# A change to a kernel

A Trainium2 kernel in raw Bass. Each change is traced through the code before it is run; then its result is given, and at the end why.

## The inputs

The reference program's inputs, by name, type and shape:

~~~text
x: float32 [64, 128, 512]
adj: float32 [64, 128, 128]
L0_gnn_n2e_q_w: float32 [512, 512]
L0_gnn_n2e_q_b: float32 [512]
L0_gnn_n2e_k_w: float32 [512, 512]
L0_gnn_n2e_k_b: float32 [512]
L0_gnn_n2e_v_w: float32 [512, 512]
L0_gnn_n2e_v_b: float32 [512]
L0_gnn_e2n_q_w: float32 [512, 512]
L0_gnn_e2n_q_b: float32 [512]
L0_gnn_e2n_k_w: float32 [512, 512]
L0_gnn_e2n_k_b: float32 [512]
L0_gnn_e2n_v_w: float32 [512, 512]
L0_gnn_e2n_v_b: float32 [512]
L0_gnn_norm1_g: float32 [512]
L0_gnn_norm1_b: float32 [512]
L0_gnn_norm2_g: float32 [512]
L0_gnn_norm2_b: float32 [512]
L0_gnn_norm3_g: float32 [512]
L0_gnn_norm3_b: float32 [512]
L0_gnn_ffn_w1: float32 [2048, 512]
L0_gnn_ffn_b1: float32 [2048]
L0_gnn_ffn_w2: float32 [512, 2048]
L0_gnn_ffn_b2: float32 [512]
~~~

## The kernel

This version passes the check below. Parts that the changes do not touch are left out, as marked.

~~~python
from contextlib import ExitStack
import concourse.bass as bass
from concourse import mybir
P = 128
D = 512
C = D // P
B = 64
T = B * P
GB = 4
GT = GB * P
NG = B // GB
H = 8
# ... lines 13 to 25 left out
PROJ = GB + 2 * C
VALUE_PLACE = (0, 1, 2, 5)
# ... lines 28 to 32 left out
def wait(engine, semaphore, value):
    if isinstance(value, int) and value <= 0:
        return
    engine.wait_ge(semaphore, value)
# ... lines 37 to 46 left out
def over_groups(engine, body, start=0):
    body(start, 0)
    body(start + 1, 1)
    with engine.Fori(start // 2 + 1, (start + NG) // 2 - 1) as i:
        body(2 * i, 0)
        body(2 * i + 1, 1)
    body(start + NG - 2, 0)
    body(start + NG - 1, 1)
def row(vector):
    return vector.rearrange("(a d) -> a d", a=1).to_broadcast([P, D])
class Shared:
    def __init__(self, nc, ctx):
# ... lines 59 to 63 left out
        self.weight_lo = {w: sb(f"weight_{w}_lo", [P, C, D], F32R) for w in "vkq"}
# ... lines 65 to 77 left out
        self.feed_forward = {n: sb(f"ffn_{n}", shape) for n, shape in {"bias_1": [P, FC], **NORM_TILES}.items()}
# ... lines 79 to 83 left out
class FeedForwardWeights:
    def __init__(self, nc, ctx, m, w1, w2):
        with ExitStack() as reused:
            def sb(n, shape, dtype=F32R):
                return reused.enter_context(nc.sbuf_tensor(n, shape, dtype))
# ... lines 89 to 93 left out
            self.hidden_hi = sb("hidden_hi", [P, 2, GT])
            self.hidden_lo = sb("hidden_lo", [P, 2, GT])
            others = [block_of(n) for n in ("w1_2", "w2_2", "w1_3", "w2_3")]
        first, second, third = ((m.weight_hi[w], m.weight_lo[w]) for w in "vkq")
        self.w1 = [first, third, others[0], others[2]]
        self.w2 = [second, second_2, others[1], others[3]]
        w1_view = w1.rearrange("(c p) n -> p c n", p=P)
        w2_view = w2.rearrange("(c p) n -> p c n", p=P)
        self.pieces = []
        for n in range(FC // 4):
            for k in range(0, C, 2):
                self.pieces.append((w1_view[:, k:k + 2, n * D:(n + 1) * D], *(w[:, k:k + 2, :] for w in self.w1[n])))
            for k in range(0, 4, 2):
                self.pieces.append((w2_view[:, 4 * n + k:4 * n + k + 2, :], *(w[:, k:k + 2, :] for w in self.w2[n])))
        self.arrived = [ctx.enter_context(nc.semaphore(f"ffn_weights_in{i}")) for i in range(2)]
        self.hi_ready, self.ready = (ctx.enter_context(nc.semaphore(f"ffn_weight_{n}")) for n in ("hi_ready", "ready"))
        self.nc = nc
    def load(self, sp, n):
        wait(sp, self.ready, n - 1)
        half = self.raw[:, 2 * (n % 2):2 * (n % 2) + 2, :]
        sp.dma_start(half, self.pieces[n][0]).then_inc(self.arrived[n % 2], 16)
    def high(self, act, n):
        act.wait_ge(self.arrived[n % 2], 16 * (n // 2 + 1))
        half = self.raw[:, 2 * (n % 2):2 * (n % 2) + 2, :]
        self.nc.scalar.copy(self.pieces[n][1], half).then_inc(self.hi_ready, 1)
    def low(self, dve, n):
        _, hi, lo = self.pieces[n]
        dve.wait_ge(self.hi_ready, n + 1)
        half = self.raw[:, 2 * (n % 2):2 * (n % 2) + 2, :]
# ... lines 123 to 128 stand in the diff
        return isinstance(group, int) and group == last_group
    def opens(group):
        return isinstance(group, int) and group % NG == 0 and group < last_group
    def over_passes(engine, body):
        for n in range(2):
            def neighbours(group, parity):
                if isinstance(group, int):
                    body(group, parity, (group - 1) // NG, n, (group + 1) // NG)
                else:
                    body(group, parity, n, n, n)
            over_groups(engine, neighbours, n * NG)
        body(last_group, 0, 1, None, None)
    def sb(n, shape, dtype, where):
        return where.enter_context(nc.sbuf_tensor(f"att_{n}", shape, dtype))
    def sem(n):
        return ctx.enter_context(nc.semaphore(f"att_{n}"))
    def bank(n):
        return ctx.enter_context(nc.psum_tensor(f"att_{n}", [P, 512], F32))
    wh, wl, source_raw, source_hi, source_lo = m.weight_hi, m.weight_lo, m.source_raw, m.source_hi, m.source_lo
    bias_v, gain_row, shift_row, normed, turned, half = m.bias_row, m.gain_row, m.shift_row, m.normed, m.turned, m.half
    proj_bank, score_bank, pt_bank = m.proj_bank, m.score_bank, m.pt_bank
    out_bank, turn_bank = bank("out"), bank("turn")
    small = m.attention
    identity, minus_max, row_sum, row_inverse = (small[n] for n in ("identity", "minus_max", "row_sum", "row_inverse"))
    bias_q, bias_k = ([small[f"bias_{w}{n}"] for n in range(2)] for w in "qk")
    pool_scratch = m.pool_scratch
    dve_scratch, stats, moments, spread, rstd = (small[n] for n in NORM_TILES)
    with ExitStack() as early:
        weight_raw = {w: sb(f"weight_{w}_raw", [P, C, D], F32, early) for w in "vkq"}
    with ExitStack() as reused:
        query_raw = sb("query_raw", [P, C, GT], F32, reused)
        query_hi = sb("query_hi", [P, C, GT], F32R, reused)
        query_lo = sb("query_lo", [P, C, GT], F32R, reused)
# ... lines 162 to 172 left out
        tokens = sb("tokens", [P, GB, D], F32, reused)
        attended = sb("attended", [P, GB, D], F32, reused)
    weights_in = {w: sem(f"weight_{w}_in") for w in "vkq"}
    constants_in, query_in, adj_in, tokens_in = sem("constants_in"), sem("query_in"), sem("adj_in"), sem("tokens_in")
    source_in, bias_v_in, norm_in = m.source_in, m.bias_row_in, m.norm_in
    weight_hi, weight_lo = sem("weight_hi"), sem("weight_lo")
    zeroed = sem("zeroed")
    source_hi_ready, source_ready = m.source_hi_ready, m.source_ready
    query_hi_ready, query_ready = sem("query_hi_ready"), sem("query_ready")
    key_half_ready = sem("key_half_ready")
    projected, proj_hi_ready, proj_split = sem("projected"), sem("proj_hi_ready"), sem("proj_split")
# ... lines 184 to 188 left out
    biased, summed, stats_ready, moments_ready = sem("biased"), sem("summed"), sem("stats_ready"), sem("moments_ready")
# ... lines 190 to 196 left out
    residual_view = residual.rearrange("(b p) d -> p b d", p=P)
    out_view = [p["out_features"].rearrange("(c p) t -> p c t", p=P) for p in passes]
    out_tokens_view = passes[1]["out_tokens"].rearrange("(b p) d -> p b d", p=P)
    @block.sync
    def _(sp):
        def weight_in(n, w):
            sp.dma_start(weight_raw[w][:], passes[n]["w" + w].rearrange("(c p) n -> p c n", p=P)).then_inc(weights_in[w], 16)
        def value_bias_in(n):
            sp.dma_start(bias_v[:], row(passes[n]["bv"])).then_inc(bias_v_in, 16)
        def norm_rows_in(n):
            for tile, data in ((gain_row[:], row(passes[n]["gain"])), (shift_row[:], row(passes[n]["shift"]))):
                sp.dma_start(tile, data).then_inc(norm_in, 16)
        sp.dma_start(source_raw[:], source_view[0][:, :, 0:GT]).then_inc(source_in, 16)
        weight_in(0, "v")
        for tile, data in ((identity[:], identity_in), (bias_q[0][:], passes[0]["bq"]), (bias_k[0][:], passes[0]["bk"]),
                           (bias_q[1][:], passes[1]["bq"]), (bias_k[1][:], passes[1]["bk"])):
            sp.dma_start(tile, data).then_inc(constants_in, 16)
        sp.dma_start(adj[:], passes[0]["adjacency"][:, 0:GB, :]).then_inc(adj_in, 16)
        weight_in(0, "k")
        weight_in(0, "q")
        value_bias_in(0)
        norm_rows_in(0)
        def body(g, parity, before, own, after):
            if not ends(g):
                following = g + 1 - after * NG
                wait(sp, source_ready, C * g + C)
                if after >= 1:
                    for s in turned_out:
                        sp.wait_ge(s, 32 * ((after - 1) * NG + following + 1))
                sp.dma_start(source_raw[:], source_view[after][:, :, bass.ds(following * GT, GT)]).then_inc(source_in, 16)
# ... lines 227 to 243 stand in the diff
                    feed_forward.load(sp, n)
            if starts(g):
                sp.wait_ge(weight_lo, 3 * C)
                for w in "vkq":
                    weight_in(1, w)
            else:
                last = g - 1 - before * NG
                for b in range(GB):
                    wait(sp, turned_copied, GB * (g - 1) + b + 1)
                    sp.dma_start(out_view[before][:, :, bass.ds(last * GT + b * P, P)], turned[:, b % 2]).then_inc(turned_out[b % 2], 16)
                if before == 1:
                    wait(sp, shifted, GB * g)
                    sp.dma_start(out_tokens_view[:, bass.ds(last * GB, GB), :], normed[:]).then_inc(tokens_out, 16)
            if isinstance(g, int) and g == NG - 1:
                sp.wait_ge(biased, GB * NG)
                value_bias_in(1)
            if isinstance(g, int) and g == NG:
                sp.wait_ge(shifted, GB * NG)
                norm_rows_in(1)
        over_passes(sp, body)
    def store_last(sp, b):
        sp.wait_ge(turned_copied, GB * (last_group - 1) + b + 1)
        sp.dma_start(out_view[1][:, :, (NG - 1) * GT + b * P:(NG - 1) * GT + (b + 1) * P], turned[:, b % 2]).then_inc(turned_out[b % 2], 16)
    def store_last_tokens(sp):
        sp.wait_ge(shifted, GB * last_group)
        sp.dma_start(out_tokens_view[:, (NG - 1) * GB:NG * GB, :], normed[:]).then_inc(tokens_out, 16)
        sp.wait_ge(turned_ready, GB * last_group)
        sp.wait_ge(tokens_out, 16 * NG)
    def copy_turned(act, g, b):
        act.wait_ge(turned_ready, GB * g + b + 1)
        wait(act, turned_out[b % 2], 16 * (2 * g + b // 2))
        nc.scalar.copy(turned[:, b % 2], turn_bank[:].rearrange("p (c t) -> p c t", c=C)).then_inc(turned_copied, 1)
    @block.scalar
    def _(act):
# ... lines 278 to 286 stand in the diff
        act.wait_ge(constants_in, 5 * 16)
        act.wait_ge(zeroed, 6)
        def value_high(g, parity, b):
            n = VALUE_PLACE[b]
            act.wait_ge(projected, PROJ * g + n + 1)
            nc.scalar.copy(v_part[parity][0][:, b, :], proj_bank[n % 2][:]).then_inc(proj_hi_ready, 1)
        def key_high(g, own, u):
            n = KEY_PLACE[u]
            act.wait_ge(projected, PROJ * g + n + 1)
            nc.scalar.activation(k_hi[0:HD, 0, :], proj_bank[n % 2][0:HD, :], ACT.Identity,
                                 bias=bias_k[own][0:HD, u:u + 1]).then_inc(key_half_ready, 1)
            nc.scalar.activation(k_hi[HD:P, 1, :], proj_bank[n % 2][HD:P, :], ACT.Identity,
                                 bias=bias_k[own][HD:P, u:u + 1]).then_inc(proj_hi_ready, 1)
        def query_high(g, own, u):
            n = QUERY_PLACE[u]
            act.wait_ge(projected, PROJ * g + n + 1)
            nc.scalar.activation(q_hi[:], proj_bank[n % 2][:], ACT.Identity, bias=bias_q[own][:, u:u + 1]).then_inc(proj_hi_ready, 1)
        def exponentials(g, u):
            for j in range(UNIT):
                act.wait_ge(masked, UNIT * (C * g + u) + j + 1)
                nc.scalar.activation(probs[:, j, :], probs[:, j, :], ACT.Exp, bias=minus_max[:, j:j + 1], scale=-1.0,
                                     accum_out=row_sum[:, u % 2, j:j + 1]).then_inc(exped, 1)
        def transposed_high(g, u, h):
            act.wait_ge(pt_ready, 2 * (C * g + u) + h + 1)
            nc.scalar.copy(pt_hi[:, 4 * h:4 * h + 4, :], pt_bank[h][:].rearrange("p (j i) -> p j i", j=4)).then_inc(pt_hi_ready, 1)
        def split_queries(g, chunks):
            if chunks[0] == 0:
                act.wait_ge(query_in, 16 * (g - NG) + 16)
                if opens(g):
                    act.wait_ge(weight_lo, 6 * C)
                else:
                    act.wait_ge(projected, PROJ * g)
            for c in chunks:
                nc.scalar.copy(query_hi[:, c, :], query_raw[:, c, :]).then_inc(query_hi_ready, 1)
        def split_source(g, parity, chunks):
            if chunks[0] == 0:
# ... lines 323 to 328 stand in the diff
                    value_high(g, parity, b)
# ... lines 330 to 344 stand in the diff
                    copy_turned(act, g - 1, 0)
                if not ends(g):
                    transposed_high(g, u - 1, 0)
                    key_high(g, own, u)
                    query_high(g, own, u)
                if turning:
                    copy_turned(act, g - 1, 1)
                if not ends(g):
                    transposed_high(g, u - 1, 1)
                if u == 1:
# ... lines 355 to 383 stand in the diff
        nc.gpsimd.tensor_scalar(spread[:], moments[:, :, 1], EPS, None, ALU.add).then_inc(spread_ready, 1)
        pool.wait_ge(spread_ready, g + 1)
        nc.gpsimd.tensor_tensor(rstd[:], spread[:], half[:], ALU.pow).then_inc(rstd_ready, 1)
    def gain_and_shift(pool, g):
        for b in range(GB):
            pool.wait_ge(centred, GB * g + b + 1)
            nc.gpsimd.tensor_tensor(normed[:, b, :], normed[:, b, :], gain_row[:], ALU.mult).then_inc(gained, 1)
            pool.wait_ge(gained, GB * g + b + 1)
            nc.gpsimd.tensor_tensor(normed[:, b, :], normed[:, b, :], shift_row[:], ALU.add).then_inc(shifted, 1)
    @block.gpsimd
    def _(pool):
        nc.gpsimd.memset(half[:], -0.5).then_inc(zeroed, 1)
        nc.gpsimd.memset(pool_scratch[:], 0.0).then_inc(zeroed, 1)
        pool.wait_ge(zeroed, 6)
        def value_low(g, parity, b):
            pool_gate(pool, proj_split, PROJ * g + VALUE_PLACE[b] + 1, pool_scratch)
            nc.gpsimd.tensor_copy(v_part[parity][1][:, b, :], v_rest[:, b % 2, :]).then_inc(v_middle_ready, 1)
            pool.wait_ge(v_middle_ready, GB * g + b + 1)
            nc.gpsimd.tensor_tensor(v_part[parity][2][:, b, :], v_rest[:, b % 2, :], v_part[parity][1][:, b, :],
                                    ALU.subtract).then_inc(values_ready, 1)
        def split_queries(g, chunks):
            for c in chunks:
                pool.wait_ge(query_hi_ready, C * (g - NG) + c + 1)
                nc.gpsimd.tensor_tensor(query_lo[:, c, :], query_raw[:, c, :], query_hi[:, c, :].bitcast(F32),
                                        ALU.subtract).then_inc(query_ready, 1)
        def split_source(g, parity, chunks):
            for c in chunks:
                pool.wait_ge(source_hi_ready, C * g + C + c + 1)
                nc.gpsimd.tensor_tensor(source_lo[1 - parity][:, c, :], source_raw[:, c, :],
                                        source_hi[1 - parity][:, c, :].bitcast(F32), ALU.subtract).then_inc(source_ready, 1)
        def body(g, parity, before, own, after):
            if ends(g):
# ... lines 416 to 423 stand in the diff
            if isinstance(g, int) and g % NG == 1:
                pool.wait_ge(norm_in, 2 * 16 * (g // NG + 1))
            if not starts(g):
                gain_and_shift(pool, g - 1)
            split_source(g, parity, range(2, 4))
            if opens(g):
                pool.wait_ge(bias_v_in, 16 * own + 16)
            pool.wait_ge(tokens_in, 16 * g + 16)
            for b in range(GB):
                nc.gpsimd.tensor_tensor(tokens[:, b, :], tokens[:, b, :], bias_v[:], ALU.add).then_inc(biased, 1)
            if own == 1 and after == 1:
                split_queries(g + 1, range(C))
        over_passes(pool, body)
    def sum_and_stats(dve, g, own, b):
        if b == 0:
            dve.wait_ge(attended_ready, C * g + C)
            if own == 1:
                wait(dve, tokens_out, 16 * (g - NG))
        dve.wait_ge(biased, GB * g + b + 1)
        wait(dve, turned_ready, GB * g)
        nc.vector.tensor_tensor(normed[:, b, :], attended[:, b, :], tokens[:, b, :], ALU.add).then_inc(summed, 1)
        dve.wait_ge(summed, GB * g + b + 1)
        nc.vector.bn_stats(stats[:, b, :], normed[:, b, :]).then_inc(stats_ready, 1)
        gate(dve, stats_ready, GB * g + b + 1, dve_scratch[:, 2 + b:3 + b])
        nc.vector.bn_aggr(moments[:, b, :], stats[:, b, :]).then_inc(moments_ready, 1)
    def centre(dve, g, graphs):
        if graphs[0] == 0:
            dve.wait_ge(rstd_ready, g + 1)
        for b in graphs:
            nc.vector.tensor_scalar(normed[:, b, :], normed[:, b, :], moments[:, b, 0:1], rstd[:, b:b + 1],
                                    ALU.subtract, ALU.mult).then_inc(centred, 1)
    @block.vector
    def _(dve):
        nc.vector.memset(k_hi[HD:P, 0, :].bitcast(F32), 0.0).then_inc(zeroed, 1)
# ... lines 458 to 465 stand in the diff
        for c in range(C):
            dve.wait_ge(source_hi_ready, c + 1)
            nc.vector.tensor_tensor(source_lo[0][:, c, :], source_raw[:, c, :], source_hi[0][:, c, :].bitcast(F32),
                                    ALU.subtract).then_inc(source_ready, 1)
        for w in "vkq":
            weights_low(0, w)
        dve.wait_ge(constants_in, 5 * 16)
        dve.wait_ge(zeroed, 6)
        def value_rest(g, parity, b):
            n = VALUE_PLACE[b]
            dve.wait_ge(proj_hi_ready, PROJ * g + n + 1)
            wait(dve, values_ready, GB * g + b - 1)
            nc.vector.tensor_tensor(v_rest[:, b % 2, :], proj_bank[n % 2][:], v_part[parity][0][:, b, :],
                                    ALU.subtract).then_inc(proj_split, 1)
        def key_low(g, own, u):
            n = KEY_PLACE[u]
            dve.wait_ge(key_half_ready, C * g + u + 1)
            nc.vector.scalar_tensor_tensor(k_lo[0:HD, 0, :], proj_bank[n % 2][0:HD, :], bias_k[own][0:HD, u:u + 1],
                                           k_hi[0:HD, 0, :].bitcast(F32), ALU.add, ALU.subtract)
            dve.wait_ge(proj_hi_ready, PROJ * g + n + 1)
            nc.vector.scalar_tensor_tensor(k_lo[HD:P, 1, :], proj_bank[n % 2][HD:P, :], bias_k[own][HD:P, u:u + 1],
                                           k_hi[HD:P, 1, :].bitcast(F32), ALU.add, ALU.subtract).then_inc(proj_split, 1)
        def query_low(g, own, u):
            n = QUERY_PLACE[u]
            dve.wait_ge(proj_hi_ready, PROJ * g + n + 1)
            nc.vector.scalar_tensor_tensor(q_lo[:], proj_bank[n % 2][:], bias_q[own][:, u:u + 1], q_hi[:].bitcast(F32),
                                           ALU.add, ALU.subtract).then_inc(proj_split, 1)
        def mask_and_maximum(g, u):
            if u == 0:
                dve.wait_ge(mask_ready, g + 1)
            for h in range(2):
                gate(dve, scored, 2 * (C * g + u) + h + 1, dve_scratch[:, h:h + 1])
                for j in range(4):
                    nc.vector.tensor_tensor_reduce(
                        out=probs[:, 4 * h + j, :], in0=score_bank[h][:, j * P:(j + 1) * P],
                        in1=mask[:, 2 * h + j // 2, :], scale=-SCALE, scalar=LARGEST, op0=ALU.add, op1=ALU.min,
                        accum_out=minus_max[:, 4 * h + j:4 * h + j + 1]).then_inc(masked, 1)
        def transposed_low(g, u, h):
            dve.wait_ge(pt_hi_ready, 2 * (C * g + u) + h + 1)
            nc.vector.tensor_tensor(pt_lo[:, 4 * h:4 * h + 4, :], pt_bank[h][:].rearrange("p (j i) -> p j i", j=4),
                                    pt_hi[:, 4 * h:4 * h + 4, :], ALU.subtract).then_inc(pt_split, 1)
        def divide(g, u):
            dve.wait_ge(exped, UNIT * (C * g + u + 1))
            nc.vector.reciprocal(row_inverse[:, u % 2, :], row_sum[:, u % 2, :]).then_inc(inverted, 1)
            dve.wait_ge(inverted, C * g + u + 1)
            dve.wait_ge(weighed, C * g + u + 1)
            nc.vector.tensor_tensor(
                attended[:, :, u * P:(u + 1) * P].rearrange("p b (h d) -> p b h d", h=2),
# ... lines 514 to 524 stand in the diff
                    if not ends(g):
                        dve.wait_ge(adj_in, 16 * g + 16)
                        wait(dve, masked, UNIT * C * g)
                        nc.vector.tensor_scalar(mask[:], adj[:], 0.0, MASKED, ALU.is_le, ALU.mult).then_inc(mask_ready, 1)
# ... lines 529 to 540 stand in the diff
                    if not ends(g):
                        key_low(g, own, 0)
                    if not starts(g):
                        sum_and_stats(dve, g - 1, before, 1)
                    if not ends(g):
                        query_low(g, own, 0)
                    if not starts(g):
                        sum_and_stats(dve, g - 1, before, 2)
# ... lines 549 to 554 stand in the diff
                if not ends(g):
                    transposed_low(g, u - 1, 0)
                    key_low(g, own, u)
                    query_low(g, own, u)
                    transposed_low(g, u - 1, 1)
                if u == 1 and not starts(g):
                    centre(dve, g - 1, range(0, 2))
# ... lines 562 to 582 stand in the diff
        wait(pe, turned_copied, GB * g + b)
        for c in range(C):
            last = nc.tensor.transpose(turn_bank[:, c * P:(c + 1) * P], normed[:, b, c * P:(c + 1) * P], identity[:])
        last.then_inc(turned_ready, 1)
    @block.tensor
    def _(pe):
        def parts(a, b):
            return ((a[0], b[0]), (a[0], b[1]), (a[1], b[0]))
        def project(g, n, products, chunks=range(C)):
            if chunks[0] == 0:
                wait(pe, proj_split, PROJ * g + n - 1)
            for c in chunks:
                for i, (stationary, moving) in enumerate(products(c)):
                    last = nc.tensor.matmul(proj_bank[n % 2][:], stationary, moving, start=(c == 0 and i == 0),
                                            stop=(c == C - 1 and i == 2))
            if chunks[-1] == C - 1:
                last.then_inc(projected, 1)
# ... lines 600 to 610 stand in the diff
            x = [s[parity] for s in (source_hi, source_lo)]
            project(g, KEY_PLACE[u], lambda c: parts([w[:, c, u * P:(u + 1) * P] for w in (wh["k"], wl["k"])],
                                                   [s[:, c, :] for s in x]), chunks)
        def queries(g, parity, own, u):
            if u == 0:
                if own == 1:
                    pe.wait_ge(query_ready, C * (g - NG) + C)
                if opens(g):
                    pe.wait_ge(weight_lo, 3 * C * own + 3 * C)
            x = (query_hi, query_lo) if own == 1 else [s[parity] for s in (source_hi, source_lo)]
            project(g, QUERY_PLACE[u], lambda c: parts([w[:, c, u * P:(u + 1) * P] for w in (wh["q"], wl["q"])],
                                                       [s[:, c, :] for s in x]))
        def scores(g, u):
            if starts(g) and u == 0:
                pe.wait_ge(zeroed, 6)
                pe.wait_ge(constants_in, 5 * 16)
            pe.wait_ge(proj_split, PROJ * g + QUERY_PLACE[u] + 1)
            for h in range(2):
                for i in range(2):
                    b = 2 * h + i
                    products = parts([q[:, b * P:(b + 1) * P] for q in (q_hi, q_lo)],
                                     [k[:, :, b * P:(b + 1) * P] for k in (k_hi, k_lo)])
                    for n, (q, k) in enumerate(products):
                        last = nc.tensor.matmul(
                            score_bank[h][:, 2 * i * P:2 * (i + 1) * P].rearrange("p (s j) -> p s j", s=2), q, k,
                            start=(n == 0), stop=(n == 2))
                last.then_inc(scored, 1)
        def transposes(g, u, h):
            pe.wait_ge(exped, UNIT * (C * g + u) + 4 * (h + 1))
# ... lines 640 to 642 left out
        def weigh(g, parity, u, h):
            if u == 0:
                pe.wait_ge(values_ready, GB * g + 2 * h + 2)
            if h == 0:
                wait(pe, attended_ready, C * g + u)
# ... lines 648 to 658 left out
        def body(g, parity, before, own, after):
            if not ends(g):
# ... lines 661 to 663 left out
            if not ends(g):
# ... lines 665 to 667 left out
            if not ends(g):
# ... lines 669 to 672 left out
            if not ends(g):
# ... lines 674 to 676 left out
            if ends(g):
                return
            for u in range(C):
                turning = u == C - 1 and not starts(g)
                if u > 0 and not ends(g):
# ... lines 682 to 686 left out
                if u > 0 and not ends(g):
# ... lines 688 to 691 left out
                if not ends(g):
# ... lines 693 to 703 left out
    return {
# ... lines 705 to 712 left out
        "banks_free": ((proj_split, PROJ * last_group), (masked, UNIT * C * last_group), (pt_split, 2 * C * last_group)),
        "residual_biased": (biased, GB * last_group),
    }
def feed_forward_pass(nc, ctx, m, block, weights, attention, source, nodes, x, b1, b2, gain, shift, out):
# ... lines 717 to 719 left out
    def ends(group):
        return isinstance(group, int) and group == NG
    def whole(group):
        return not (isinstance(group, int) and group >= NG - 1)
# ... lines 724 to 728 left out
    tokens = m.normed
    x_tile = m.turned[:].rearrange("p i c t -> p i (c t)")
    bias_1 = m.feed_forward["bias_1"]
    pool_scratch = m.pool_scratch
    dve_scratch, stats, moments, spread, rstd = (m.feed_forward[n] for n in NORM_TILES)
    up_bank = m.proj_bank
    down_bank = m.score_bank + m.pt_bank
    bias_1_in, tokens_in = sem("bias_1_in"), sem("tokens_in")
    source_in, source_hi_ready, source_ready = m.source_in, m.source_hi_ready, m.source_ready
    x_in = [sem("x_in0"), sem("x_in1")]
    before = 2 * NG
    raised, activated, hidden_hi_ready, hidden_ready = sem("raised"), sem("activated"), sem("hidden_hi_ready"), sem("hidden_ready")
    lowered, biased, summed = sem("lowered"), sem("biased"), sem("summed")
# ... lines 742 to 750 left out
    AHEAD = 4
    TURNS = 8
    @block.sync
    def _(sp):
# ... lines 755 to 757 left out
        def load_source(g):
            wait(sp, source_ready, C * (before + g))
            for s in m.turned_out:
                sp.wait_ge(s, 32 * (NG + g + 1))
            sp.dma_start(source_raw[:], source_view[:, :, bass.ds(g * GT, GT)]).then_inc(source_in, 16)
        load_source(1)
        for n in range(AHEAD, len(weights.pieces)):
# ... lines 765 to 770 left out
        def body(g, parity):
            if whole(g) and not starts(g):
                load_source(g + 1)
            if not starts(g):
                for b in range(GB):
# ... lines 776 to 778 left out
                    if b >= 2:
                        if ends(g) and b % 2 == 1:
                            sp.wait_ge(odd_step, 3)
                        else:
                            sp.wait_ge(topped, GB * (g - 1) + (1 if ends(g) else b - 1))
                    sp.dma_start(x_tile[:, b % 2, :], x_view[:, (g - 1) * GB + b, :] if isinstance(g, int)
                                 else x_view[:, bass.ds((g - 1) * GB + b, 1), :].rearrange("p b d -> p (b d)")).then_inc(x_in[b % 2], 16)
                if ends(g):
                    for b in range(GB):
                        sp.wait_ge(centred, 2 * GB * (g - 1) + GB + b + 1)
                        sp.dma_start(out_view[:, (g - 1) * GB + b, :], tokens[:, b, :]).then_inc(last_stored, 16)
                    return
                wait(sp, centred, 2 * GB * g)
                sp.dma_start(out_view[:, bass.ds((g - 1) * GB, GB), :], tokens[:]).then_inc(stored, 16)
            if not ends(g):
                wait(sp, stored, 16 * g)
                sp.dma_start(tokens[:], nodes_view[:, bass.ds(g * GB, GB), :]).then_inc(tokens_in, 16)
        over_groups(sp, body)
        body(NG, 0)
        sp.wait_ge(stored, 16 * (NG - 1))
        sp.wait_ge(last_stored, 16 * GB)
    @block.scalar
    def _(act):
# ... lines 802 to 805 left out
        def body(g, parity):
            for c in range(FC):
                if not ends(g):
                    act.wait_ge(raised, FC * g + c + 1)
                    wait(act, hidden_ready, FC * g + c - 1)
# ... lines 811 to 813 left out
                    if starts(g) and AHEAD + c < len(weights.pieces):
                        weights.high(act, AHEAD + c)
# ... lines 816 to 822 left out
        body(NG, 0)
    @block.gpsimd
    def _(pool):
        attention["inverse_spread"](pool)
        attention["gain_and_shift"](pool)
        def finish():
            g = NG - 1
# ... lines 830 to 836 left out
            for n, b in enumerate((0, 2)):
                step = GB * g + n + 1
                pool.wait_ge(centred, 2 * GB * g + b + 1)
                nc.gpsimd.tensor_tensor(tokens[:, b, :], tokens[:, b, :], gain_row[:], ALU.mult).then_inc(gained, 1)
                pool.wait_ge(gained, step)
                nc.gpsimd.tensor_tensor(tokens[:, b, :], tokens[:, b, :], shift_row[:], ALU.add).then_inc(shifted, 1)
                pool.wait_ge(shifted, step)
                pool.wait_ge(x_in[0], 16 * (2 * g + n + 1))
                nc.gpsimd.tensor_tensor(tokens[:, b, :], tokens[:, b, :], x_tile[:, 0, :], ALU.add).then_inc(topped, 1)
            pool.wait_ge(moments_ready, 2 * GB * NG)
# ... lines 847 to 856 left out
        def body(g, parity):
            if not starts(g):
# ... lines 859 to 861 left out
                for b in range(GB):
                    n = GB * (g - 1) + b + 1
                    pool.wait_ge(centred, 2 * GB * (g - 1) + b + 1)
                    nc.gpsimd.tensor_tensor(tokens[:, b, :], tokens[:, b, :], gain_row[:], ALU.mult).then_inc(gained, 1)
                    pool.wait_ge(gained, n)
                    nc.gpsimd.tensor_tensor(tokens[:, b, :], tokens[:, b, :], shift_row[:], ALU.add).then_inc(shifted, 1)
                    pool.wait_ge(shifted, n)
                    pool.wait_ge(x_in[b % 2], 16 * (2 * (g - 1) + b // 2 + 1))
                    nc.gpsimd.tensor_tensor(tokens[:, b, :], tokens[:, b, :], x_tile[:, b % 2, :], ALU.add).then_inc(topped, 1)
                inverse_spread(g - 1, 1)
            if whole(g):
                for c in range(C):
                    pool.wait_ge(source_hi_ready, C * (before + g) + C + c + 1)
                    nc.gpsimd.tensor_tensor(source_lo[1 - parity][:, c, :], source_raw[:, c, :],
                                            source_hi[1 - parity][:, c, :].bitcast(F32), ALU.subtract).then_inc(source_ready, 1)
            if not ends(g):
                if starts(g):
                    pool.wait_ge(m.bias_row_in, 3 * 16)
                pool.wait_ge(tokens_in, 16 * g + 16)
                for b in range(GB):
                    nc.gpsimd.tensor_tensor(tokens[:, b, :], tokens[:, b, :], bias_2[:], ALU.add).then_inc(biased, 1)
# ... lines 883 to 885 left out
    def _(dve):
        def moments_of(g, norm, b):
            n = 2 * GB * g + GB * norm + b + 1
            nc.vector.bn_stats(stats[:, b, :], tokens[:, b, :]).then_inc(stats_ready, 1)
            gate(dve, stats_ready, n, dve_scratch[:, b:b + 1])
            nc.vector.bn_aggr(moments[:, b, :], stats[:, b, :]).then_inc(moments_ready, 1)
        def centre(g, norm):
            dve.wait_ge(rstd_ready, 2 * g + norm + 1)
            for b in range(GB):
                nc.vector.tensor_scalar(tokens[:, b, :], tokens[:, b, :], moments[:, b, 0:1], rstd[:, b:b + 1],
                                        ALU.subtract, ALU.mult).then_inc(centred, 1)
        def finish():
            g = NG - 1
            def second_moments(n, b):
# ... lines 900 to 904 left out
                nc.vector.bn_stats(stats[:, b, :], tokens[:, b, :]).then_inc(stats_ready, 1)
                dve.wait_ge(stats_ready, 2 * GB * g + GB + n + 1)
                nc.vector.bn_aggr(moments[:, b, :], stats[:, b, :]).then_inc(moments_ready, 1)
            for b in range(GB):
                dve.wait_ge(lowered, GB * g + b + 1)
                dve.wait_ge(biased, GB * g + b + 1)
                nc.vector.tensor_tensor(tokens[:, b, :], down_bank[b][:], tokens[:, b, :], ALU.add).then_inc(summed, 1)
                dve.wait_ge(summed, GB * g + b + 1)
                moments_of(g, 0, b)
            for b in range(GB):
                dve.wait_ge(rstd_ready, 2 * g + b // 2 + 1)
                nc.vector.tensor_scalar(tokens[:, b, :], tokens[:, b, :], moments[:, b, 0:1], rstd[:, b:b + 1],
                                        ALU.subtract, ALU.mult).then_inc(centred, 1)
            for n, b in enumerate((1, 3)):
                dve.wait_ge(centred, 2 * GB * g + b + 1)
                nc.vector.tensor_tensor(tokens[:, b, :], tokens[:, b, :], gain_row[:], ALU.mult).then_inc(odd_step, 1)
                dve.wait_ge(odd_step, 3 * n + 1)
                nc.vector.tensor_tensor(tokens[:, b, :], tokens[:, b, :], shift_row[:], ALU.add).then_inc(odd_step, 1)
# ... lines 923 to 927 left out
                nc.vector.tensor_tensor(tokens[:, b, :], tokens[:, b, :], x_tile[:, 1, :], ALU.add).then_inc(odd_step, 1)
# ... lines 929 to 931 left out
            for b in range(GB):
                nc.vector.tensor_scalar(tokens[:, b, :], tokens[:, b, :], moments[:, b, 0:1], rstd[:, b:b + 1],
                                        ALU.subtract, ALU.mult).then_inc(centred, 1)
        def body(g, parity):
            for c in range(FC):
                if not ends(g):
                    dve.wait_ge(hidden_hi_ready, FC * g + c + 1)
                    nc.vector.tensor_tensor(hidden_lo[:, c % 2, :], hidden[:, c % 2, :], hidden_hi[:, c % 2, :].bitcast(F32),
                                            ALU.subtract).then_inc(hidden_ready, 1)
                if starts(g):
                    if AHEAD + c < len(weights.pieces):
                        weights.low(dve, AHEAD + c)
# ... lines 944 to 948 left out
                if c == 0:
                    for b in range(GB):
                        dve.wait_ge(lowered, GB * (g - 1) + b + 1)
                        dve.wait_ge(biased, GB * (g - 1) + b + 1)
                        nc.vector.tensor_tensor(tokens[:, b, :], down_bank[b][:], tokens[:, b, :], ALU.add).then_inc(summed, 1)
                if 2 <= c < 2 + GB:
                    b = c - 2
                    dve.wait_ge(summed, GB * (g - 1) + b + 1)
# ... lines 957 to 968 left out
    def _(pe):
        for semaphore, value in attention["banks_free"]:
            pe.wait_ge(semaphore, value)
        def parts(a, b):
            return ((a[0], b[0]), (a[0], b[1]), (a[1], b[0]))
        def up(g, parity, c):
# ... lines 975 to 978 left out
            wait(pe, activated, FC * g + c - 1)
            products = [p for k in range(C)
                        for p in parts([w[:, k, (c % 4) * P:(c % 4 + 1) * P] for w in weights.w1[c // 4]],
# ... lines 982 to 985 left out
        def down(g, c):
# ... lines 987 to 989 left out
            if c == 0:
                wait(pe, summed, GB * g)
            for b in range(GB):
                products = parts([h[:, c % 2, b * P:(b + 1) * P] for h in (hidden_hi, hidden_lo)],
# ... lines 994 to 998 left out
        def body(g, parity):
            for c in range(FC):
                if not ends(g):
# ... lines 1002 to 1004 left out
                if c > 0 and not ends(g):
# ... lines 1006 to 1009 left out
        body(NG, 0)
# ... lines 1011 to 1065 left out
~~~

## The check

Each version is built for the chip and then run in the instruction-level simulator with its race detector on. The run must end, and the outputs must be finite and agree with the reference within bounds. A version can fail by a data race, a semaphore race, a deadlock, NaN or inf, wrong values, a read of memory that it has not written, or a refusal by the build. The simulator fills memory that was never written with NaN and refuses most reads of bytes that still belong to an earlier tile. The race detector takes semaphore waits and drains, with what follows from them, as order. Queue order serves between TensorE's matmuls and transposes, except in the row-tile case below; on another engine it does not order a compute instruction's write after an earlier compute instruction's read, whatever the distance. It also counts as data races, when nothing orders them, two engines on one PSUM bank and 32-partition quadrant, reads included; two matmuls from different row tiles of one tiling mode into one bank and quadrant; and two Pool instructions in which different Q7 cores both read or both write the same 16 partitions, the cores being counted from each operand's start partition. A wait on an engine's compute instruction covers its earlier compute instructions. Most reads of SBUF or PSUM bytes last written under another tensor's name are refused, padding included.

## Change 1, to the kernel above

~~~diff
--- before.py
+++ after.py
@@ -123,6 +123,7 @@
         self.nc.vector.tensor_tensor(lo, half, hi.bitcast(F32), ALU.subtract).then_inc(self.ready, 1)
 def attention_passes(nc, ctx, m, block, passes, feed_forward, nodes_features, residual, identity_in):
     last_group = 2 * NG
+    AHEAD = ((0,), (1,), (2, 3), ())
     def starts(group):
         return isinstance(group, int) and group == 0
     def ends(group):
@@ -227,17 +228,17 @@
                 if after < 2:
                     wait(sp, mask_ready, g + 1)
                     sp.dma_start(adj[:], passes[after]["adjacency"][:, bass.ds(following * GB, GB), :]).then_inc(adj_in, 16)
+            if ends(g):
+                return
+            if not ends(g):
+                wait(sp, summed, GB * g)
+                sp.dma_start(tokens[:], residual_view[:, bass.ds((g - own * NG) * GB, GB), :]).then_inc(tokens_in, 16)
                 if after == 1:
                     if own == 0:
                         sp.wait_ge(weight_lo, 4 * C)
                     else:
                         wait(sp, query_ready, C * following)
                     sp.dma_start(query_raw[:], query_view[:, :, bass.ds(following * GT, GT)]).then_inc(query_in, 16)
-            if ends(g):
-                return
-            if not ends(g):
-                wait(sp, summed, GB * g)
-                sp.dma_start(tokens[:], residual_view[:, bass.ds((g - own * NG) * GB, GB), :]).then_inc(tokens_in, 16)
             if after == 2:
                 sp.wait_ge(query_ready, C * NG)
                 for n in range(4):
@@ -278,9 +279,10 @@
         act.wait_ge(source_in, 16)
         for c in range(C):
             nc.scalar.copy(source_hi[0][:, c, :], source_raw[:, c, :]).then_inc(source_hi_ready, 1)
-        def weights_high(n, w):
-            act.wait_ge(weights_in[w], 16 * n + 16)
-            for c in range(C):
+        def weights_high(n, w, chunks=range(C)):
+            for c in chunks:
+                if c == 0:
+                    act.wait_ge(weights_in[w], 16 * n + 16)
                 nc.scalar.copy(wh[w][:, c, :], weight_raw[w][:, c, :]).then_inc(weight_hi, 1)
         for w in "vkq":
             weights_high(0, w)
@@ -323,6 +325,15 @@
                 act.wait_ge(source_in, 16 * g + 32)
             for c in chunks:
                 nc.scalar.copy(source_hi[1 - parity][:, c, :], source_raw[:, c, :]).then_inc(source_hi_ready, 1)
+        def weights_ahead(g, own, after, u):
+            if own == after:
+                return
+            if u == 0:
+                act.wait_ge(projected, PROJ * g + VALUE_PLACE[GB - 1] + 1)
+            if after == 1:
+                weights_high(1, "v", AHEAD[u])
+            elif u < 2:
+                feed_forward.high(act, u)
         def body(g, parity, before, own, after):
             for b in range(2):
                 if not ends(g):
@@ -330,15 +341,22 @@
                 if not starts(g):
                     transposed_high(g - 1, C - 1, b)
                 if own == 1 and opens(g):
-                    split_queries(g, range(2 * b, 2 * b + 2))
+                    weights_high(1, "q", range(2 * b, 2 * b + 2))
             if ends(g):
+                feed_forward.high(act, 2)
+                feed_forward.high(act, 3)
                 return
+            if own == 1 and opens(g):
+                split_queries(g, range(0, 2))
+            value_high(g, parity, 2)
+            if own == 1 and opens(g):
+                split_queries(g, range(2, 4))
             if not ends(g):
-                value_high(g, parity, 2)
                 key_high(g, own, 0)
                 query_high(g, own, 0)
                 value_high(g, parity, 3)
                 exponentials(g, 0)
+                weights_ahead(g, own, after, 0)
             for u in range(1, C):
                 turning = u == C - 1 and not starts(g)
                 if turning:
@@ -355,29 +373,19 @@
                     split_source(g, parity, range(0, 2))
                 if u == 2:
                     split_source(g, parity, range(2, 4))
-                    if own != after:
-                        act.wait_ge(projected, PROJ * g + VALUE_PLACE[GB - 1] + 1)
-                        if after == 1:
-                            weights_high(1, "v")
-                        else:
-                            feed_forward.high(act, 0)
-                            feed_forward.high(act, 1)
                 if turning:
                     copy_turned(act, g - 1, 2)
                 if u == C - 1 and own == 1 and after == 1:
                     split_queries(g + 1, range(C))
                 if not ends(g):
                     exponentials(g, u)
+                    weights_ahead(g, own, after, u)
                 if turning:
                     copy_turned(act, g - 1, 3)
             if own != after:
                 act.wait_ge(projected, PROJ * NG * after)
                 if after == 1:
                     weights_high(1, "k")
-                    weights_high(1, "q")
-                else:
-                    feed_forward.high(act, 2)
-                    feed_forward.high(act, 3)
         over_passes(act, body)
     def inverse_spread(pool, g):
         pool_gate(pool, moments_ready, GB * g + GB, pool_scratch)
@@ -416,8 +424,6 @@
                 return
             for b in range(GB):
                 value_low(g, parity, b)
-                if b < 2 and own == 1 and opens(g):
-                    split_queries(g, range(2 * b, 2 * b + 2))
             if not starts(g):
                 inverse_spread(pool, g - 1)
             split_source(g, parity, range(0, 2))
@@ -458,8 +464,8 @@
         nc.vector.memset(k_hi[0:HD, 1, :].bitcast(F32), 0.0).then_inc(zeroed, 1)
         nc.vector.memset(k_lo[HD:P, 0, :].bitcast(F32), 0.0).then_inc(zeroed, 1)
         nc.vector.memset(k_lo[0:HD, 1, :].bitcast(F32), 0.0).then_inc(zeroed, 1)
-        def weights_low(n, w):
-            for c in range(C):
+        def weights_low(n, w, chunks=range(C)):
+            for c in chunks:
                 dve.wait_ge(weight_hi, C * (3 * n + "vkq".index(w)) + c + 1)
                 nc.vector.tensor_tensor(wl[w][:, c, :], weight_raw[w][:, c, :], wh[w][:, c, :].bitcast(F32),
                                         ALU.subtract).then_inc(weight_lo, 1)
@@ -514,11 +520,27 @@
                 out_bank[:].rearrange("p (b h d) -> p b h d", b=GB, h=2),
                 row_inverse[:, u % 2, :].rearrange("p (b h o) -> p b h o", b=GB, o=1).to_broadcast([P, GB, 2, HD]),
                 ALU.mult).then_inc(attended_ready, 1)
+        def weights_ahead(own, after, u):
+            if own == after:
+                return
+            if after == 1:
+                weights_low(1, "v", AHEAD[u])
+            elif u < 2:
+                feed_forward.low(dve, u)
+        def first_queries(g, own, chunks):
+            if not (own == 1 and opens(g)):
+                return
+            for c in chunks:
+                dve.wait_ge(query_hi_ready, c + 1)
+                nc.vector.tensor_tensor(query_lo[:, c, :], query_raw[:, c, :], query_hi[:, c, :].bitcast(F32),
+                                        ALU.subtract).then_inc(query_ready, 1)
         def body(g, parity, before, own, after):
             if ends(g):
                 transposed_low(g - 1, C - 1, 0)
                 transposed_low(g - 1, C - 1, 1)
+                feed_forward.low(dve, 2)
                 divide(g - 1, C - 1)
+                feed_forward.low(dve, 3)
                 return
             for u in range(C):
                 if u == 0:
@@ -529,12 +551,18 @@
                         value_rest(g, parity, 0)
                     if not starts(g):
                         transposed_low(g - 1, C - 1, 0)
+                    if own == 1 and opens(g):
+                        weights_low(1, "q", range(0, 2))
                     if not ends(g):
                         value_rest(g, parity, 1)
                     if not starts(g):
                         transposed_low(g - 1, C - 1, 1)
+                    if own == 1 and opens(g):
+                        weights_low(1, "q", range(2, 4))
+                    first_queries(g, own, range(0, 2))
                     if not ends(g):
                         value_rest(g, parity, 2)
+                    first_queries(g, own, range(2, 4))
                     if not starts(g):
                         divide(g - 1, C - 1)
                         sum_and_stats(dve, g - 1, before, 0)
@@ -549,6 +577,7 @@
                     if not ends(g):
                         value_rest(g, parity, 3)
                         mask_and_maximum(g, 0)
+                        weights_ahead(own, after, 0)
                     if not starts(g):
                         sum_and_stats(dve, g - 1, before, 3)
                     continue
@@ -562,21 +591,11 @@
                 if not ends(g):
                     mask_and_maximum(g, u)
                     divide(g, u - 1)
+                    weights_ahead(own, after, u)
                 if u == 1 and not starts(g):
                     centre(dve, g - 1, range(2, GB))
-                if u == 2 and own != after:
-                    if after == 1:
-                        weights_low(1, "v")
-                    else:
-                        feed_forward.low(dve, 0)
-                        feed_forward.low(dve, 1)
-            if own != after:
-                if after == 1:
-                    weights_low(1, "k")
-                    weights_low(1, "q")
-                else:
-                    feed_forward.low(dve, 2)
-                    feed_forward.low(dve, 3)
+            if own != after and after == 1:
+                weights_low(1, "k")
         over_passes(dve, body)
     def turn(pe, g, b):
         pe.wait_ge(shifted, GB * g + b + 1)
@@ -600,11 +619,12 @@
         def values(g, parity, own, b):
             if b == 0:
                 pe.wait_ge(source_ready, C * g + C)
-                if opens(g):
-                    pe.wait_ge(weight_lo, 3 * C * own + C)
             x = [s[parity] for s in (source_hi, source_lo)]
-            project(g, VALUE_PLACE[b], lambda c: parts([s[:, c, b * P:(b + 1) * P] for s in x],
-                                          [w[:, c, :] for w in (wh["v"], wl["v"])]))
+            for c in range(C):
+                if opens(g) and b == 0:
+                    pe.wait_ge(weight_lo, 3 * C * own + c + 1)
+                project(g, VALUE_PLACE[b], lambda c: parts([s[:, c, b * P:(b + 1) * P] for s in x],
+                                                           [w[:, c, :] for w in (wh["v"], wl["v"])]), range(c, c + 1))
         def keys(g, parity, own, u, chunks=range(C)):
             if opens(g) and u == 0:
                 pe.wait_ge(weight_lo, 3 * C * own + 2 * C)
~~~

### Trace

**Step 1. Hunks in order.**
1. `AHEAD`: v chunks per u.
2. sp: the `query_raw` load (semaphores `weight_lo`, `query_ready`, `query_in`) moves below the `tokens` load.
3. `weights_high` takes chunks; its `weights_in` wait sits at c == 0.
4. Act `weights_ahead`: writes `wh["v"]` or FFN pieces 0 and 1 per u.
5. Act body: q weights move into the opening group; `split_queries` moves around `value_high(g, parity, 2)`; pieces 2 and 3 move to the ends branch.
6. Act: the old u == 2 block and the q and piece 2/3 tail go; `weights_ahead` calls come in.
7. Pool loses the opening `split_queries`.
8. `weights_low` takes chunks.
9. DVE gains `weights_ahead` and `first_queries` (writes `query_lo`, increments `query_ready`); its ends branch does pieces 2 and 3.
10. DVE body: q low and first queries at u == 0, v low per u, tail only k.
11. PE `values` goes chunk by chunk, with a `weight_lo` wait per chunk.

**Step 2. Do the weight counts still match?** C = 4 and NG = 16. Act's order in pass 1 is v (group 15, chunks 0; 1; 2,3; none), k (tail of 15), q (group 16). So `weight_hi` runs 13–16, 17–20, 21–24. DVE waits `C * (3 * n + "vkq".index(w)) + c + 1`: v 13–16, k 17–20, q 21–24, in the same order. `weight_lo` follows: v reaches 16, k 20, q 24. PE waits `3 * C * own + c + 1` = 13..16 for v, 20 for k, 24 for q. In pass 0 it waits 1..4. The counts agree. The calls with chunks (1,), (2,3) and range(2,4) make no DMA wait, but the call with c = 0 on the same queue made it earlier.

**Step 3. Is v overwritten while PE still reads it?** In group 15 `own != after`, and at u = 0 act waits `projected, PROJ * g + VALUE_PLACE[GB - 1] + 1` = 12·15+6 = 186. Place 5 is the last value projection, and places are projected in number order, so all v reads are done. DVE writes `wl["v"]` only after `weight_hi`, hence after that wait. In group 31 the wait is 378, before pieces 0 and 1 go into the same tiles; DVE follows through `hi_ready`. For k, the tail wait `PROJ * NG * after` remains (192, then 384). The q copies come after it on act, and pieces 2 and 3 come after 384. For middle groups `own == after` returns, so the Fori body is unchanged on act and DVE.

**Step 4. Chunked `values`.** `project` with range(c, c+1): the `proj_split` wait at c = 0, `start` at c = 0 and i = 0, `stop` at c = 3, the increment at c = 3. The lambda's own `c` hides the loop's. `last` is bound on each call. There is one accumulation group in one bank with nothing between, and one `projected` increment per value. Sound.

**Step 5. Can the raw weights be overwritten early?** `query_raw`, `query_hi` and `query_lo` (8 KiB each) are the first tiles allocated after `early` closes, and the v, k, q raw tiles have the same size and order. So they should coincide one for one. The `query_raw` load waits `weight_lo` 4C = 16: v high and low have been read. `query_hi` is written by act after `weight_lo, 6 * C` = 24: k and q have been read. `query_lo` is written by DVE; queue order does not order that write after DVE's own reads of raw q. It waits for `query_hi_ready`, however, which act raises only after 24, and that covers those reads.

**Step 6. First queries moved from Pool to DVE.** Operands: SBUF fp32 raw, `query_hi` bitcast to F32, output F32R, the same form as DVE's `source_lo`. The wait `query_hi_ready` c+1 = 1..4 orders act's write; act waited for `query_in` 16, so the raw bytes have landed. `query_ready` now has two incrementing engines. Could a wait mix them? Pool's first increment (5) needs `query_hi_ready` 5, which needs act's split for group 17, which needs `query_in` 32, and sp issues that load after `wait(sp, query_ready, C * following)` = 4. So 1–4 are all DVE's and 5 comes later. PE's wait at 4 precedes too: act's next split waits `projected` 12·17. The total is 4 + 15·4 = 64, matching sp's `C * NG`. Pool's writes of `query_lo` follow PE's reads by that same wait.

**Step 7. Deadlock in group 16?** Act: value 0, transposed 0, q 0–1, value 1, transposed 1, q 2–3, split 0–1, value 2, split 2–3. DVE: rest 0, low 0, q 0–1, rest 1, low 1, q 2–3, queries 0–1, rest 2, queries 2–3, then `divide`. Each DVE item needs only act items that stand before act's next wait on DVE. Act's wait for 24 stands after q 2–3, and DVE reaches q 2–3 without needing anything behind it. Value 2 needs `proj_split` 12·16+1, given by rest 0. `value_rest(2)` needs `values_ready` from Pool's value 0, which no longer has query work around it. PE's body is partly left out (lines 661–676), but its query projection is at place 4, after value 2, and DVE finishes `first_queries` before anything that needs place 4. `weigh(15, 3)` needs `divide(15, 2)`, done in group 15.

**Step 8. sp in group 15.** The `tokens` load now comes first (`summed` 60, set at u = 0 of DVE's group 15 for group 14). Then sp waits for `weight_lo` 16, reached at u = 2. Until then the stores of group 14 are held back; `copy_turned(14, ...)` begins only at u = 3, and its third copy needs those stores. By then sp is free. DVE's low at u = 2 needs act's high after `exponentials(15, 2)`, which needs only `masked`, raised just before on DVE. No cycle.

**Step 9. Feed-forward pieces.** sp in group 31: load 0 and 1 without `ready`, load 2 waits 1 (low 0 at u = 0), load 3 waits 2 (low 1 at u = 1). Each reuses a half of `raw` that `low(n - 2)` has finished with, and that comes after `high(n - 2)`. The stores of group 30 follow, before act needs them at u = 3. In the ends branch act runs `transposed_high` twice, then pieces 2 and 3. DVE runs its two lows, piece 2, `divide`, piece 3. Counts `arrived` 32 and 32, `hi_ready` 3 and 4. `divide(31, 3)` depends on PE and `exped`, not on the pieces. The FFN goes on with n = 4 in the same order. PE's waits on these pieces are left out; the order of increments they would count is unchanged.

**Step 10. PSUM and same-engine hazards.** The added instructions touch SBUF only, so no new bank meeting arises. DVE does not read `wl` or `query_lo`. Moving `value_high(2)` out of its `if` is harmless, since the ends branch has returned. Removing Pool's two calls removes no wait that another Pool instruction relied on: `value_low` has its own gate on `proj_split`.

**Step 11. Weighing.** No fault stands. The riskiest new access is DVE's `query_lo` write over raw q, closed by `act.wait_ge(weight_lo, 6 * C)` through `query_hi_ready`. What risk remains lies in the omitted PE order and tile layout. The forecast is that this version passes.

Verdict before the run: it passes the check (chance of passing: 88 in 100).

### Result

The version deadlocked.

~~~text
DeadlockException: Deadlock detected!
simulate(): machine quiescent with 66 timeline(s) still parked — deadlock:
  core 0 I-11231: parked on SemWait { wait: SyncWait { sync_type: semaphore, id: 135, ant_name: Some("att_pt_split"), wait_mode: sem_ge_imm, wait_value: Some(249), wait_reg: None }, receive_overhead_ns: 29 }
  core 0 I
~~~

## Trying a fix

The legible wait is `att_pt_split` at 249 = 2·4·31 + 1, the first increment of group 31. It comes from `transposed_low(31, 0, 0)` at u = 1, so DVE has stopped earlier. At u = 0 the added `weights_ahead(own, after, 0)` runs `feed_forward.low(dve, 0)`, which waits for `hi_ready` 1. Act's `feed_forward.high(act, 0)` waits for `arrived[0]` 16 from sp's load of piece 0. In group 31 sp first waits for `summed` 4·31 = 124, and that increment is DVE's `sum_and_stats(dve, g - 1, before, 3)`, placed just behind the new call. That closes the cycle. The repair can put the 124th `summed` before DVE's wait. Swapping the two calls does so and keeps the piece at u = 0. At u = 1 and 2 that sum has already been issued.

~~~diff
--- before.py
+++ after.py
@@ -578,7 +578,7 @@
                         value_rest(g, parity, 3)
                         mask_and_maximum(g, 0)
-                        weights_ahead(own, after, 0)
                     if not starts(g):
                         sum_and_stats(dve, g - 1, before, 3)
+                    weights_ahead(own, after, 0)
                     continue
                 if not ends(g):
~~~

DVE now raises `summed` 124 before it waits for piece 0, so sp can load pieces 0 and 1. Piece 2 follows `ready` 1 and piece 3 follows `ready` 2 at u = 1; the stores of group 30 are needed only at u = 3. Counts and tiles are unchanged, and group 15 has no such dependence on sp. The remaining risk is a race or a wrong value behind the deadlock, in left-out layout or feed-forward lines. Chance of passing: 88 in 100.

The patched version passed the check.

The pass confirms that this deadlock is gone; the patched version was not run on a chip. The patch cures the fault: both instructions stay at u = 0 in another order. It gives up only their old place, so `low` 0 in group 31 and v chunk 0 in group 15 now follow the fourth sum. Another place, which was not run, is sp: pieces 0 and 1 could be loaded before its `summed` wait but still after its `query_ready` wait, if the left-out layout keeps `raw` clear of `tokens`.

## Why change 1 failed

The deciding rule comes from the code: an engine cannot pass a wait whose increment depends, through other queues, on an instruction that stands behind the wait in its own queue. Before the change, both `feed_forward.low` calls stood at `u == 2`, after all four sums of the previous group. A chip would hang too; the Trainium skill's page on hangs lists unsatisfiable semaphore waits as a cause.

The trace in hindsight. Step 9 went wrong. It began with "load 0 and 1 without `ready`" and took those loads as free, without listing sp's earlier waits in group 31. `wait(sp, summed, GB * g)` stands before `if after == 2:` in the printed diff.

Step 8 quoted the same wait for group 15 as "set at u = 0 of DVE's group 15" but did not place it against the inserted call. Group 15 survives because its v weights are requested in group 0 by `weight_in(1, w)`. In group 31 the data is requested only after the sum. Writing the last increment of `summed` beside the `arrived` wait would have closed the loop before the run.

Step 7 looked for a cycle only in group 16. Step 9's sentence that the stores of group 30 follow the loads did not hold either, because sp never reached them, and step 11's "No fault stands" fell with it.

To carry over. When a wait on loaded data moves earlier on an engine, list every wait the loading queue passes before that load, and check that none needs, directly or through other queues, an increment which that engine makes later. Do this for each branch, since here group 15's data was requested long before and group 31's was not.
